# A change to a kernel

A Trainium2 kernel in raw Bass. Each change is traced through the code before it is run; then its result is given, and at the end why.

## The inputs

From the reference program:

~~~python
kernel_name = 'mk_vit_tower_postln_d1_tok_img768_r4_e30c38'
~~~

The reference program's inputs, by name, type and shape:

~~~text
x: float32 [16, 3, 96, 96]
L0_tok_W_emb: float32 [768, 192]
L0_tok_b_emb: float32 [192]
L0_tok_pos_embedding: float32 [1, 37, 192]
L0_tok_cls_token: float32 [1, 1, 192]
L0_attn_Wq: float32 [12, 192, 16]
L0_attn_Wk: float32 [12, 192, 16]
L0_attn_Wv: float32 [12, 192, 16]
L0_attn_bq: float32 [12, 16]
L0_attn_bk: float32 [12, 16]
L0_attn_bv: float32 [12, 16]
L0_attn_Wo: float32 [192, 192]
L0_attn_bo: float32 [192]
L0_ffn_Wr: float32 [192, 8]
L0_ffn_br: float32 [8]
L0_ffn_Wgu: float32 [8, 192, 384]
L0_ffn_bgu: float32 [8, 384]
L0_ffn_Wd: float32 [8, 192, 192]
L0_ffn_bd: float32 [8, 192]
~~~

## The kernel

This version passes the check below. Parts that the changes do not touch are left out, as marked.

~~~python
from contextlib import ExitStack
import concourse.bass as bass
from concourse import mybir
F32 = mybir.dt.float32
F32R = mybir.dt.float32r
BF16 = mybir.dt.bfloat16
U32 = mybir.dt.uint32
ALU = mybir.AluOpType
ACT = mybir.ActivationFunctionType
AX_X = mybir.AxisListType.X
P = 128
IMAGES, SEQ, D = 16, 37, 192
TOKENS = IMAGES * SEQ
HALF = TOKENS // 2
DB = D - P
PATCH_DIM = 768
CHUNKS = PATCH_DIM // P
HEADS, HD = 12, 16
PAIRS, MEMBERS = IMAGES // 2, 2
QG = 3
QH = HEADS // QG
VG = 4
VH = HEADS // VG
VW = 64
PAIR_TOKENS = MEMBERS * SEQ
SCORES = HEADS * SEQ
KEYS = VH * SEQ
EXPERTS, INNER = 8, 192
FT = EXPERTS * INNER // P
TILES = 5
PADDED = TILES * P
LAST = TOKENS - (TILES - 1) * P
PARTS = [(0, 2), (2, 5)]
X_RING = 4
LOTS = 6
TL = FT // LOTS
LOT_GU = TL * P
LOT = 4 * LOT_GU + TL * D
PIECES = 2 * LOTS
PIECE = LOT // 2
STAGES = 4
ATT_SCALE = 0.25
ALPHA, LIMIT, EPS = 1.702, 7.0, 1e-5
MASKED = -1e37
_COLS = [("pos_a", SEQ), ("pos_b", SEQ), ("bemb_a", 1), ("bemb_b", 1), ("cls_a", 1), ("cls_b", 1),
# ... lines 46 to 48 left out
COL = {}
_at = 0
for _name, _n in _COLS:
    COL[_name] = (_at, _at + _n)
    _at += _n
SMALL = _at
def part_range(part):
    a, b = PARTS[part]
    return a * P, min(b * P, TOKENS) - a * P
def build_program(nc, x_t, w_emb, small, w_qk, w_v, w_o, sel, w_experts, out):
    with ExitStack() as ctx:
        def sb(stack, name, shape, dt=F32):
            return stack.enter_context(nc.sbuf_tensor(name, shape, dt))
        def sem(name):
            return ctx.enter_context(nc.semaphore(name))
        sm = sb(ctx, "sm", [P, SMALL])
# ... lines 65 to 95 left out
        zeros_bf = sb(ctx, "zeros_bf", [P, 512], BF16)
        stage = sb(ctx, "stage", [P, STAGES, PIECE])
        with ExitStack() as early:
            x_hi = sb(early, "x_hi", [P, X_RING, TOKENS], F32R)
            x_lo = sb(early, "x_lo", [P, X_RING, TOKENS], F32R)
            x_raw = sb(early, "x_raw", [P, CHUNKS, TOKENS])
            we_raw = sb(early, "we_raw", [P, CHUNKS, D])
            we_sb = sb(early, "we_sb", [P, CHUNKS, 2 * D], F32R)
            sel_raw = sb(early, "sel_raw", [40, FT * P])
            wqk_raw = sb(early, "wqk_raw", [P, 2, 2, D])
            wv_raw = sb(early, "wv_raw", [P, 2, D])
        experts_hi = sb(ctx, "experts_hi", [P, LOTS, LOT], F32R)
        experts_lo = sb(ctx, "experts_lo", [P, LOTS, LOT], F32R)
        ctx_t = sb(ctx, "ctx_t", [P, 2, PADDED])
        with ExitStack() as att:
            keys = sb(att, "keys", [P, QG, PAIRS, QH, SEQ])
            values = sb(att, "values", [KEYS, MEMBERS, PAIRS, VG, VW])
            queries = sb(att, "queries", [P, QG, PAIRS, PAIR_TOKENS])
            rep = [sb(att, f"rep_{n}", [P, IMAGES, VH, SEQ], F32R) for n in ("ahi", "alo", "bst")]
            wv_hi = sb(att, "wv_hi", [P, 2, D], F32R)
            wv_lo = sb(att, "wv_lo", [P, 2, D], F32R)
            with ExitStack() as proj:
                wqk_hi = sb(proj, "wqk_hi", [P, 2, 2, QG, 3 * DB], F32R)
                wqk_lo = sb(proj, "wqk_lo", [P, 2, 2, QG, 3 * DB], F32R)
                h_ahi = sb(proj, "h_ahi", [P, TOKENS], F32R)
                h_alo = sb(proj, "h_alo", [P, TOKENS], F32R)
                h_bst = sb(proj, "h_bst", [P, TOKENS], F32R)
            shifted = sb(att, "shifted", [PAIR_TOKENS, 2, SCORES])
            expd = sb(att, "expd", [PAIR_TOKENS, 2, SCORES])
            probs = sb(att, "probs", [PAIR_TOKENS, 2, SCORES])
            probs_t = sb(att, "probs_t", [KEYS, 2, VG, PAIR_TOKENS])
            top_score = sb(att, "top_score", [PAIR_TOKENS, 2, HEADS])
            prob_sum = sb(att, "prob_sum", [PAIR_TOKENS, 2, HEADS])
            prob_inv = sb(att, "prob_inv", [PAIR_TOKENS, 2, HEADS])
            NMAX = part_range(1)[1]
            GU_RING, RING = 5, 5
            gate = sb(att, "gate", [P, GU_RING, NMAX])
# ... lines 133 to 142 left out
        bank = [ctx.enter_context(nc.psum_tensor(f"bank{i}", [P, 512], F32)) for i in range(8)]
# ... lines 144 to 150 left out
        zeros_done = sem("zeros_done")
        zero_fill = sem("zero_fill")
        pool_zero = sem("pool_zero")
        prep_done = sem("prep_done")
        const_done, const_hi_done, const_lo_done = (
            sem(n) for n in ("const_done", "const_hi_done", "const_lo_done"))
        x_hi_done, x_lo_done = sem("x_hi_done"), sem("x_lo_done")
        we_hi_done, we_lo_done = sem("we_hi_done"), sem("we_lo_done")
        emb_chunk, emb_done = sem("emb_chunk"), sem("emb_done")
        res_b_part, res_done, h_hi_done, h_lo_done = sem("res_b_part"), sem("res_done"), sem("h_hi_done"), sem("h_lo_done")
        wqk_hi_done, wqk_lo_done = sem("wqk_hi_done"), sem("wqk_lo_done")
        qk_ps, q_done, k_done = (sem(n) for n in ("qk_ps", "q_done", "k_done"))
        rep_done, v_ps, v_done = sem("rep_done"), sem("v_ps"), sem("v_done")
        scores_ps, top_done, shift_done, exp_done = (
            sem(n) for n in ("scores_ps", "top_done", "shift_done", "exp_done"))
        sum_done, inv_done, probs_done = sem("sum_done"), sem("inv_done"), sem("probs_done")
        probs_ps, probs_t_done, ctx_ps, ctx_done = (
            sem(n) for n in ("probs_ps", "probs_t_done", "ctx_ps", "ctx_done"))
        y_ps, stats_done, mv_done, std_done, rstd_done, h1_done = (
            sem(n) for n in ("y_ps", "stats_done", "mv_done", "std_done", "rstd_done", "h1_done"))
        h1t_ps, h1_hi_done, h1_lo_done = sem("h1t_ps"), sem("h1_hi_done"), sem("h1_lo_done")
# ... lines 172 to 182 left out
        y2_done, stats2_done, mv2_done, std2_done, rstd2_done, result_done = (
            sem(n) for n in ("y2_done", "stats2_done", "mv2_done", "std2_done", "rstd2_done", "result_done"))
        def col(name, rows=P):
            a, b = COL[name]
            return sm[0:rows, a:b]
        def router_weights():
            return sm[:, COL["wr_a"][0]:COL["wr_b"][1]].rearrange("d (r e) -> d r e", r=2)
        units = [(part, t) for part in range(2) for t in range(FT)]
        UNITS = len(units)
        SPREAD = (2, 2, (8, 16))
        HIDDEN = (4, 4, (8, 13, 18))
        LO = (5, 5, (9, 14, 19))
        DOWN = (6, 6, (10, 15, 20))
        def due(u, step):
            lag, first, sooner = step
            def upto(v):
                return min(UNITS, v + 1 - lag + sum(v >= c for c in sooner)) if v >= first else 0
            return range(upto(u - 1), upto(u))
        GLU_ON_DVE = 2
        LAST_STEP = UNITS + DOWN[0] - len(DOWN[2])
        FIRST_PART_DOWN = next(u for u in range(LAST_STEP) if FT - 1 in due(u, DOWN))
        def tiles_down(u):
            return sum(PARTS[part][1] - PARTS[part][0] for part, _ in units[:u + 1])
        def acc(i):
            rows = LAST if i == TILES - 1 else P
            j = i if i < 2 else 0
            return bank[DOWN_BANK[i]][0:rows, j * D:(j + 1) * D]
        def expert_weights(t, half):
            at = (t % TL) * P
            return [slice((2 * r + half) * LOT_GU + at, (2 * r + half) * LOT_GU + at + P) for r in range(2)]
        def down_weights(t):
            at = 4 * LOT_GU + (t % TL) * D
            return slice(at, at + D)
        QK_BANK = (5, 6, 7, 4, 0, 1)
        SCORES_BANK, VALUES_BANK, PROBS_BANK, CTX_BANK = (6, 7), (4, 2), 5, 3
        Y_BANK = (0, 1, 7, 5, 3)
        H1T_BANK = ((2, 0), (5, 7))
        ROUTER_BANK = (4, 5)
        GATE_BANK, UP_BANK = (0, 2), (1, 6)
        DOWN_BANK = (4, 4, 5, 7, 4)
        def spread_bank(u):
            return 7 if 3 <= u < FT and u % 2 else 3
        WARM_UP = 9
        POSITIONS = 16
        def slots(t, half):
            return t.rearrange("d (m p k) -> d p m k", m=MEMBERS, p=PAIRS)[:, 4 * half:4 * half + 4]
        def qk_bank(g, w):
            return bank[QK_BANK[2 * g + 1 - w]][:, 0:HALF].rearrange("d (p k) -> d p k", p=PAIRS)
        def by_pair(t):
            return t.rearrange("d (p m k) -> d p m k", p=PAIRS // 2, m=MEMBERS)
        block = ctx.enter_context(nc.Block())
        @block.sync
        def _(sp):
            sp.dma_start(we_raw[:, 0, :], w_emb[:, 0, :]).then_inc(we_first_in, 16)
            for c in range(CHUNKS):
                sp.dma_start(x_raw[:, c, :], x_t[:, c, :]).then_inc(x_in[c], 16)
                if c == 0:
                    sp.dma_start(we_raw[:, 1:, :], w_emb[:, 1:, :]).then_inc(we_in, 16)
            sp.dma_start(wqk_raw[:], w_qk).then_inc(wqk_in, 16)
            sp.dma_start(sm[:], small).then_inc(small_in, 16)
            sp.dma_start(wv_raw[:], w_v).then_inc(wv_in, 16)
            sp.dma_start(sel_raw[:], sel).then_inc(sel_in, 16)
            for k in range(PIECES):
                if k >= STAGES:
                    sp.wait_ge(split_done, k - STAGES + 1)
                sp.dma_start(stage[:, k % STAGES, :], w_experts[:, k // 2, k % 2 * PIECE:(k % 2 + 1) * PIECE])\
                    .then_inc(stage_in[k], 16)
                if k == STAGES - 1:
                    sp.dma_start(wo_sb[:], w_o).then_inc(wo_in, 16)
            def store(n, a, b):
                sp.dma_start(out[a * P:b * P, :].rearrange("(i t) d -> t i d", t=P), result[:, a:b, :])\
                    .then_inc(out_done[n], 16)
            sp.wait_ge(result_done, 2)
            store(0, 0, 2)
            sp.wait_ge(last_done, 1)
            sp.dma_start(out[(TILES - 1) * P:TOKENS, :], result[0:LAST, TILES - 1, :]).then_inc(out_done[1], 16)
            sp.wait_ge(result_done, 4)
            store(2, 2, 4)
            for n in range(3):
                sp.wait_ge(out_done[n], 16)
        @block.gpsimd
        def _(pool):
            pool.memset(wqk_hi[:].bitcast(F32), 0.0).then_inc(pool_zero, 1)
            for c in range(CHUNKS):
                pool.wait_ge(we_first_in if c == 0 else we_in, 16)
                pool.tensor_scalar(we_sb[:, c, 0:D], we_raw[:, c, :], 1.0, 1.0, ALU.mult, ALU.mult)\
                    .then_inc(we_hi_done, 1)
                pool.wait_ge(we_hi_done, c + 1)
                pool.tensor_tensor(we_sb[:, c, 2 * P:3 * P], we_raw[:, c, 0:P], we_sb[:, c, 0:P].bitcast(F32),
                                   ALU.subtract).then_inc(we_lo_done, 1)
                pool.tensor_tensor(we_sb[:, c, D:2 * P], we_raw[:, c, P:D], we_sb[:, c, P:D].bitcast(F32),
                                   ALU.subtract).then_inc(we_lo_done, 1)
            pool.wait_ge(wqk_in, 16)
            pool.wait_ge(pool_zero, 1)
            pool.wait_ge(zero_fill, 1)
            for r in range(2):
                for w in range(2):
                    dst = wqk_hi[:, w, r, :, DB:2 * DB]
                    src = wqk_raw[:, w, r, :].rearrange("p (g c) -> p g c", g=QG)
                    pool.tensor_scalar(dst, src, 1.0, 1.0, ALU.mult, ALU.mult).then_inc(wqk_hi_done, 1)
                    pool.wait_ge(wqk_hi_done, 2 * r + w + 1)
                    pool.tensor_tensor(wqk_lo[:, w, r, :, DB:2 * DB], src, dst.bitcast(F32),
                                       ALU.subtract).then_inc(wqk_lo_done, 1)
            pool.memset(queries[:], 0.0).then_inc(pool_zero, 1)
            needs = ((2, 0), (2, 2), (4, 4))
            for dst, src, (hi, lo) in zip(rep, (h_ahi, h_alo, h_bst), needs):
                pool.wait_ge(h_hi_done, hi)
                if lo:
                    pool.wait_ge(h_lo_done, lo)
                view = src[:].bitcast(F32).rearrange("d (s k) -> d s k", s=IMAGES)
                pool.tensor_scalar(dst[:], view.unsqueeze(2).broadcast_to([P, IMAGES, VH, SEQ]), 1.0, 1.0,
                                   ALU.mult, ALU.mult).then_inc(rep_done, 1)
            pool.wait_ge(sel_in, 16)
            pool.tensor_scalar(sel_sb[:], sel_raw[:], 1.0, 1.0, ALU.mult, ALU.mult).then_inc(sel_done, 1)
            pool.memset(ctx_t[:, :, TOKENS:PADDED], 0.0).then_inc(pool_zero, 1)
            pool.wait_ge(emb_done, 4)
            pool.wait_ge(wqk_lo_done, 4)
            pool.wait_ge(wv_lo_done, 1)
            pool.wait_ge(sel_done, 1)
            def split_lo(k):
                lot, cols = k // 2, slice(k % 2 * PIECE, (k % 2 + 1) * PIECE)
                pool.wait_ge(split_hi, k + 1)
                pool.tensor_tensor(experts_lo[:, lot, cols], stage[:, k % STAGES, :],
                                   experts_hi[:, lot, cols].bitcast(F32), ALU.subtract).then_inc(split_done, 1)
            split_lo(0)
            split_lo(1)
            for p in range(PAIRS):
# ... lines 310 to 313 left out
                pool.tensor_tensor(
                    probs[:, p % 2, :].rearrange("q (h k) -> q h k", h=HEADS),
                    expd[:, p % 2, :].rearrange("q (h k) -> q h k", h=HEADS),
                    prob_inv[:, p % 2, :].unsqueeze(2).broadcast_to([PAIR_TOKENS, HEADS, SEQ]),
                    ALU.mult).then_inc(probs_done, 1)
                if p < PAIRS - 2:
                    split_lo(p + 2)
# ... lines 321 to 339 left out
        def _(act):
            def deviations(*tiles):
                for i in tiles:
                    act.wait_ge(mv_done, i + 1)
                    act.activation(std[:, i:i + 1], mv[:, i, 1:2], ACT.Sqrt, bias=eps[:]).then_inc(std_done, 1)
            def h1_rounded(part):
                c0 = PARTS[part][0] * P
                n = (PARTS[part][1] - PARTS[part][0]) * P
                bank_a, bank_b = H1T_BANK[part]
                act.wait_ge(h1t_ps, 2 * part + 1)
                act.activation(h1_ahi[:, c0:c0 + n], bank[bank_a][:, 0:n], ACT.Copy).then_inc(h1_hi_done, 1)
                act.wait_ge(h1t_ps, 2 * part + 2)
                act.activation(h1_bst[0:DB, c0:c0 + n], bank[bank_b][0:DB, 0:n], ACT.Copy)\
                    .then_inc(h1_hi_done, 1)
            def shares(part):
                a, b = PARTS[part]
                act.wait_ge(router, 6 * part + 5)
                for k, sign in ((0, 1.0), (1, -1.0)):
                    act.activation(share[:, k, a:b], gap[:, a:b], ACT.Sigmoid, scale=sign).then_inc(share_done, 1)
            def route_rounded(part):
                a, b = PARTS[part]
                act.wait_ge(route_ps, part + 1)
                act.activation(route_st[0:EXPERTS, a * P:b * P],
                               bank[ROUTER_BANK[part]][0:EXPERTS, 0:(b - a) * P],
                               ACT.Copy).then_inc(route_hi_done, 1)
# ... lines 365 to 378 left out
            for n in range(4):
                half, res, dst = n % 2, (res_a, res_b)[n // 2], (h_ahi[:], h_bst[0:DB, :])[n // 2]
                cols = slice(half * HALF, (half + 1) * HALF)
                act.wait_ge(res_done, n + 1)
                act.activation(slots(dst, half), by_pair(res[:, cols]), ACT.Copy).then_inc(h_hi_done, 1)
            def split_hi_piece(k):
                lot, cols = k // 2, slice(k % 2 * PIECE, (k % 2 + 1) * PIECE)
                act.wait_ge(stage_in[k], 16)
                act.activation(experts_hi[:, lot, cols], stage[:, k % STAGES, :], ACT.Copy).then_inc(split_hi, 1)
            act.wait_ge(emb_done, 4)
            split_hi_piece(0)
            split_hi_piece(1)
            act.wait_ge(pool_zero, 2)
            for g in range(QG):
                act.wait_ge(qk_ps, 2 * g + 2)
                src = qk_bank(g, 0)
                for m in range(MEMBERS):
                    rows = slice(m * DB, (m + 1) * DB)
                    act.activation(queries[rows, g, :, m * SEQ:(m + 1) * SEQ], src[rows], ACT.Identity,
                                   bias=sm[rows, COL["bq"][0] + g:COL["bq"][0] + g + 1]).then_inc(q_done, 1)
            for p in range(PAIRS + 3):
                if p < PAIRS:
                    act.wait_ge(shift_done, p + 1)
                    if p >= 2:
                        act.wait_ge(probs_done, p - 1)
                    act.activation(expd[:, p % 2, :], shifted[:, p % 2, :], ACT.Exp, scale=ATT_SCALE)\
                        .then_inc(exp_done, 1)
                if 2 <= p < PAIRS + 2 and p != PAIRS:
                    q = p - 2
                    act.wait_ge(probs_ps, q + 1)
# ... lines 409 to 413 left out
                if p >= 3 and p != PAIRS:
                    q = p - 3
                    act.wait_ge(ctx_ps, q + 1)
                    for c in range(2):
                        act.activation(ctx_t[:, c, q * PAIR_TOKENS:(q + 1) * PAIR_TOKENS],
                                       bank[CTX_BANK][:, c * PAIR_TOKENS:(c + 1) * PAIR_TOKENS], ACT.Identity,
                                       bias=sm[:, COL["bv"][0] + c:COL["bv"][0] + c + 1]).then_inc(ctx_done, 1)
                if p < PAIRS - 1:
                    split_hi_piece(p + 2)
# ... lines 423 to 435 left out
            def hidden_hi(u):
                n = part_range(units[u][0])[1]
                r = u % RING
                act.wait_ge(hid_done, u + 1)
                if u >= RING:
                    act.wait_ge(down_ps, tiles_down(u - RING))
                act.activation(hid_hi[:, r, 0:n], hid[:, r, 0:n], ACT.Copy).then_inc(hid_hi_done, 1)
            for u in range(LAST_STEP):
# ... lines 444 to 462 left out
                for v in due(u, HIDDEN):
                    if v == UNITS - 2:
                        act.wait_ge(mv2_done, 2)
                        act.activation(std[:, 0:2], mv[:, 0:2, 1], ACT.Sqrt, bias=eps[:]).then_inc(std2_done, 1)
                    hidden_hi(v)
                if u == 3:
# ... lines 469 to 471 left out
            act.wait_ge(mv2_done, TILES)
            act.activation(std[:, 2:TILES], mv[:, 2:TILES, 1], ACT.Sqrt, bias=eps[:]).then_inc(std2_done, 1)
            i = TILES - 1
            act.wait_ge(shift2_done, 1)
            act.activation(result[0:LAST, i, :], acc(i), ACT.Identity, bias=shift2[0:LAST, :],
                           scale=rstd[0:LAST, i:i + 1]).then_inc(last_done, 1)
        @block.vector
        def _(dve):
            dve.memset(zeros_bf[:], 0.0).then_inc(zeros_done, 1)
            dve.memset(eps[:], EPS).then_inc(prep_done, 1)
            dve.memset(route_st[:].bitcast(F32), 0.0).then_inc(prep_done, 1)
            dve.memset(res_a[:, TOKENS:PADDED], 0.0).then_inc(prep_done, 1)
            dve.memset(res_b[:, TOKENS:PADDED], 0.0).then_inc(prep_done, 1)
            for e in range(EXPERTS):
                dve.memset(expert_ids[:, e:e + 1], float(e)).then_inc(prep_done, 1)
            dve.memset(wqk_lo[:].bitcast(F32), 0.0).then_inc(zero_fill, 1)
            dve.memset(values[:, :, :, :, VH * HD:VW], 0.0).then_inc(zero_fill, 1)
            for c in range(CHUNKS):
                dve.wait_ge(x_hi_done, c + 1)
                if c >= X_RING:
                    dve.wait_ge(emb_chunk, c - X_RING + 1)
                dve.tensor_tensor(x_lo[:, c % X_RING, :], x_raw[:, c, :], x_hi[:, c % X_RING, :].bitcast(F32),
                                  ALU.subtract).then_inc(x_lo_done, 1)
            dve.wait_ge(small_in, 16)
            for part, rows in (("a", P), ("b", DB)):
                pos, bias, cls = (col(f"{n}_{part}", rows) for n in ("pos", "bemb", "cls"))
                dve.tensor_scalar(pos[:, 1:SEQ], pos[:, 1:SEQ], bias, None, ALU.add).then_inc(prep_done, 1)
                dve.tensor_scalar(pos[:, 0:1], pos[:, 0:1], cls, None, ALU.add).then_inc(prep_done, 1)
            dve.wait_ge(prep_done, POSITIONS)
            def embedded(n):
                half, res, rows, part = n % 2, (res_a, res_b)[n // 2], (P, DB)[n // 2], "ab"[n // 2]
                dve.wait_ge(emb_done, n + 1)
                dve.tensor_tensor(
                    res[:, half * HALF:(half + 1) * HALF].rearrange("d (b k) -> d b k", k=SEQ),
                    bank[n][0:rows, 0:HALF].rearrange("d (b k) -> d b k", k=SEQ),
                    col(f"pos_{part}", rows).unsqueeze(1).broadcast_to([rows, IMAGES // 2, SEQ]),
                    ALU.add).then_inc(res_done if n < 2 else res_b_part, 1)
                if n >= 2:
                    dve.wait_ge(res_b_part, n - 1)
# ... lines 511 to 513 left out
            def rests(n):
                half, res = n % 2, (res_a, res_b)[n // 2]
                hi, lo = ((h_ahi[:], h_alo[:]), (h_bst[0:DB, :], h_bst[DB:P, :]))[n // 2]
                dve.wait_ge(res_done, n + 1)
                dve.wait_ge(h_hi_done, n + 1)
                dve.tensor_tensor(slots(lo, half), by_pair(res[:, half * HALF:(half + 1) * HALF]),
                                  slots(hi.bitcast(F32), half), ALU.subtract).then_inc(h_lo_done, 1)
            dve.wait_ge(wv_hi_done, 1)
            dve.wait_ge(we_lo_done, 2 * CHUNKS)
            dve.tensor_tensor(wv_lo[:], wv_raw[:], wv_hi[:].bitcast(F32), ALU.subtract)\
                .then_inc(wv_lo_done, 1)
            for n in range(5):
                if n < 4:
                    embedded(n)
                if n >= 1:
                    rests(n - 1)
            for g in range(QG):
                dve.wait_ge(qk_ps, 2 * g + 1)
                bias = sm[:, COL["bk"][0] + g:COL["bk"][0] + g + 1]
                for h in range(QH):
                    keep = sm[:, COL["head_mask"][0] + h:COL["head_mask"][0] + h + 1]
                    dve.tensor_scalar(keys[:, g, :, h, :], qk_bank(g, 1), bias, keep, ALU.add, ALU.mult)\
                        .then_inc(k_done, 1)
            def value_rows(p):
                dve.wait_ge(v_ps, p + 1)
                if p == 0:
                    dve.wait_ge(zero_fill, 2)
                src = bank[VALUES_BANK[p % 2]][0:KEYS, 0:MEMBERS * D].rearrange("k (s c) -> k s c", c=VH * HD)
                keep = col("value_mask", KEYS).unsqueeze(1).broadcast_to([KEYS, MEMBERS * VG, VH * HD])
                dst = values[:, :, p, :, 0:VH * HD]
                dve.tensor_tensor(dst, src.rearrange("k (m g) c -> k m g c", m=MEMBERS),
                                  keep.rearrange("k (m g) c -> k m g c", m=MEMBERS), ALU.mult)\
                    .then_inc(v_done, 1)
            def by_head(t):
                return t.rearrange("q (h k) -> q h k", h=HEADS)
            def pair_step(p):
                if p < PAIRS:
                    src = by_head(bank[SCORES_BANK[p % 2]][0:PAIR_TOKENS, 0:SCORES])
                    dve.wait_ge(scores_ps, p + 1)
                    dve.tensor_reduce(top_score[:, p % 2, :], src, AX_X, ALU.max).then_inc(top_done, 1)
                if p >= 1:
                    q = p - 1
# ... lines 556 to 558 left out
                if p < PAIRS:
# ... lines 560 to 562 left out
                    dve.tensor_tensor(by_head(shifted[:, p % 2, :]), src,
                                      top_score[:, p % 2, :].unsqueeze(2).broadcast_to([PAIR_TOKENS, HEADS, SEQ]),
                                      ALU.subtract).then_inc(shift_done, 1)
                if p >= 1:
                    dve.wait_ge(sum_done, q + 1)
# ... lines 568 to 570 left out
            def norm_stats(i):
                dve.wait_ge(y_ps, i + 1)
                dve.bn_stats(stats[:, i, :], bank[Y_BANK[i]][:, 0:D]).then_inc(stats_done, 1)
                dve.wait_ge(stats_done, i + 1)
                dve.bn_aggr(mv[:, i, :], stats[:, i, :]).then_inc(mv_done, 1)
            def norm_apply(i):
                dve.wait_ge(std_done, i + 1)
                dve.reciprocal(rstd[:, i:i + 1], std[:, i:i + 1]).then_inc(rstd_done, 1)
                dve.wait_ge(rstd_done, i + 1)
                dve.wait_ge(mv_done, i + 1)
                dve.tensor_scalar(h1[:, i, :], bank[Y_BANK[i]][:, 0:D], mv[:, i, 0:1], rstd[:, i:i + 1],
                                  ALU.subtract, ALU.mult).then_inc(h1_done, 1)
            def h1_rests(part):
                c0 = PARTS[part][0] * P
                n = (PARTS[part][1] - PARTS[part][0]) * P
                bank_a, bank_b = H1T_BANK[part]
                dve.wait_ge(h1_hi_done, 2 * part + 1)
                dve.tensor_tensor(h1_alo[:, c0:c0 + n], bank[bank_a][:, 0:n],
                                  h1_ahi[:, c0:c0 + n].bitcast(F32), ALU.subtract).then_inc(h1_lo_done, 1)
                dve.wait_ge(h1_hi_done, 2 * part + 2)
                dve.tensor_tensor(h1_bst[DB:P, c0:c0 + n], bank[bank_b][0:DB, 0:n],
                                  h1_bst[0:DB, c0:c0 + n].bitcast(F32), ALU.subtract).then_inc(h1_lo_done, 1)
            for p in range(PAIRS + 1):
                if p == 0:
# ... lines 595 to 598 left out
                if p == 2:
                    dve.tensor_scalar(bu1[:], col("bu"), 1.0, None, ALU.add).then_inc(const_lo_done, 1)
                if p == 3:
                    dve.wait_ge(const_hi_done, 2)
# ... lines 603 to 673 left out
            def route_rests(part):
                a, b = PARTS[part]
                dve.wait_ge(route_hi_done, part + 1)
                dve.tensor_tensor(route_st[32:40, a * P:b * P], bank[ROUTER_BANK[part]][0:EXPERTS, 0:(b - a) * P],
                                  route_st[0:EXPERTS, a * P:b * P].bitcast(F32), ALU.subtract)\
                    .then_inc(route_lo_done, 1)
            def gates(u):
# ... lines 681 to 694 left out
                dve.tensor_scalar(up[:, r, 0:n], bank[UP_BANK[u % 2]][:, 0:n], bu1[:, t:t + 1], LIMIT + 1.0,
                                  ALU.add, ALU.min).then_inc(up_done, 1)
            def hidden(u):
                n = part_range(units[u][0])[1]
# ... lines 699 to 709 left out
                dve.scalar_tensor_tensor(out=hid[:, r, 0:n], in0=up[:, u % GU_RING, 0:n], scalar=1.0 - LIMIT,
                                         in1=glu[:, r, 0:n], op0=ALU.max, op1=ALU.mult).then_inc(hid_done, 1)
            def hidden_lo(u):
                n = part_range(units[u][0])[1]
                r = u % RING
                dve.wait_ge(hid_hi_done, u + 1)
                if u >= RING:
                    dve.wait_ge(down_ps, tiles_down(u - RING))
                dve.tensor_tensor(hid_lo[:, r, 0:n], hid[:, r, 0:n], hid_hi[:, r, 0:n].bitcast(F32),
                                  ALU.subtract).then_inc(hid_lo_done, 1)
            def sum_h1(i):
                dve.wait_ge(down_ps, tiles_down(FT - 1))
                dve.tensor_tensor(y2[:, i, :], acc(i), h1[:, i, :], ALU.add).then_inc(y2_done, 1)
            def before_norm(i):
                return y2[:, i, :] if i < 2 else acc(i)
            def sum_stats(*tiles):
                for i in tiles:
                    rows = LAST if i == TILES - 1 else P
                    if i < 2:
                        dve.wait_ge(y2_done, i + 1)
                    else:
                        dve.wait_ge(down_ps, tiles_down(UNITS - 1) - (TILES - 1 - i))
                    dve.bn_stats(stats[0:rows, i, :], before_norm(i)).then_inc(stats2_done, 1)
                for n, i in enumerate(tiles):
                    rows = LAST if i == TILES - 1 else P
                    dve.wait_ge(stats2_done, tiles[0] + n + 1)
                    dve.bn_aggr(mv[0:rows, i, :], stats[0:rows, i, :]).then_inc(mv2_done, 1)
            def results(lot, tiles):
                a, b = PARTS[lot]
# ... lines 739 to 746 left out
                for i in tiles:
                    rows = LAST if i == TILES - 1 else P
                    dve.tensor_scalar(result[0:rows, i, :], before_norm(i), mv[0:rows, i, 0:1],
                                      rstd[0:rows, i:i + 1], ALU.subtract, ALU.mult).then_inc(result_done, 1)
            norm_stats(2)
            h1_rests(0)
# ... lines 753 to 792 left out
        def _(pe):
# ... lines 794 to 797 left out
            HI_TERMS = ((0, a_hi), (1, a_hi), (2, b_both), (3, b_both), (0, a_lo), (1, a_lo))
            LO_TERMS = ((0, a_hi), (1, a_hi), (2, b_both), (3, b_both))
            def embed(b, w, x, c, start, stop):
                half = b % 2
                return pe.matmul(bank[b][:, 0:HALF], we_sb[:, c, w],
                                 x[:, c % X_RING, half * HALF:(half + 1) * HALF], start=start, stop=stop)
            for c in range(CHUNKS - 2):
# ... lines 805 to 809 left out
                for b, w in LO_TERMS:
                    mm = embed(b, w, x_lo, c, False, False)
                mm.then_inc(emb_chunk, 1)
            pe.wait_ge(we_lo_done, 2 * CHUNKS)
            pe.wait_ge(x_hi_done, CHUNKS)
            pe.wait_ge(x_lo_done, CHUNKS)
            for out_bank in range(4):
                for c in (CHUNKS - 2, CHUNKS - 1):
                    for terms, x in ((HI_TERMS, x_hi), (LO_TERMS, x_lo)):
                        for b, w in terms:
                            if b == out_bank:
                                mm = embed(b, w, x, c, False, c == CHUNKS - 1 and x is x_lo)
                mm.then_inc(emb_done, 1)
            A_HI, A_LO, B_ALL = ((wqk_hi, 0, h_ahi), (wqk_lo, 0, h_ahi)), ((wqk_hi, 0, h_alo),), \
                ((wqk_hi, 1, h_bst), (wqk_lo, 1, h_bst))
            def query_keys(n, terms):
                g, w = n // 2, 1 - n % 2
                for m in range(MEMBERS):
                    wc = slice(DB - m * DB, DB - m * DB + P)
                    hc = slice(m * HALF, (m + 1) * HALF)
                    for wt, r, h in terms:
                        mm = pe.matmul(bank[QK_BANK[n]][:, 0:HALF], wt[:, w, r, g, wc], h[:, hc],
                                       start=(h is h_ahi and m == 0 and wt is wqk_hi),
                                       stop=(h is h_bst and m == 1 and wt is wqk_lo))
                if h is h_bst:
                    mm.then_inc(qk_ps, 1)
            EARLY = 4
            pe.wait_ge(wqk_lo_done, 2)
            pe.wait_ge(h_hi_done, 2)
            for n in range(EARLY):
                query_keys(n, A_HI)
            pe.wait_ge(h_lo_done, 2)
            for n in range(EARLY):
                query_keys(n, A_LO)
            pe.wait_ge(wqk_lo_done, 4)
            pe.wait_ge(h_hi_done, 4)
            pe.wait_ge(h_lo_done, 4)
            for n in range(2 * QG):
                if n < EARLY:
                    query_keys(n, B_ALL)
                else:
                    query_keys(n, A_HI + A_LO + B_ALL)
            def scores(p):
                ps = bank[SCORES_BANK[p % 2]]
                if p == 0:
                    pe.wait_ge(const_done, 2)
                    pe.wait_ge(q_done, 2 * QG)
                    pe.wait_ge(k_done, QG * QH)
                if p >= 2:
                    pe.wait_ge(shift_done, p - 1)
                pe.matmul(ps[0:PAIR_TOKENS, 0:SCORES].rearrange("q (h k) -> q h k", h=HEADS),
                          ident_bf[0:PAIR_TOKENS, 0:PAIR_TOKENS],
                          causal_bf[0:PAIR_TOKENS, :].unsqueeze(1).broadcast_to([PAIR_TOKENS, HEADS, SEQ]),
                          start=True, stop=False)
                for g in range(QG):
                    mm = pe.matmul(ps[0:PAIR_TOKENS, g * QH * SEQ:(g + 1) * QH * SEQ], queries[:, g, p, :],
                                   keys[:, g, p].rearrange("d h k -> d (h k)"), start=False, stop=(g == QG - 1))
                mm.then_inc(scores_ps, 1)
            def pair_values(p):
                if p == 0:
                    pe.wait_ge(rep_done, 3)
                    pe.wait_ge(wv_lo_done, 1)
                    pe.wait_ge(q_done, 2 * QG - 2)
                if p >= 2:
                    pe.wait_ge(v_done, p - 1)
                for m in range(MEMBERS):
                    terms = ((rep[0], wv_hi, 0), (rep[0], wv_lo, 0), (rep[1], wv_hi, 0),
                             (rep[2], wv_hi, 1), (rep[2], wv_lo, 1))
                    for k, (h, wt, r) in enumerate(terms):
                        mm = pe.matmul(bank[VALUES_BANK[p % 2]][0:KEYS, m * D:(m + 1) * D],
                                       h[:, m * PAIRS + p].rearrange("d v k -> d (v k)"), wt[:, r, :],
                                       start=(k == 0), stop=(k == 4))
                mm.then_inc(v_ps, 1)
            def turn(p):
                pe.wait_ge(probs_done, p + 1)
                if p >= 1:
                    pe.wait_ge(probs_t_done, p)
                for g in range(VG):
                    mm = pe.transpose(bank[PROBS_BANK][0:KEYS, g * PAIR_TOKENS:(g + 1) * PAIR_TOKENS],
                                      probs[:, p % 2, g * KEYS:(g + 1) * KEYS],
                                      sm[0:PAIR_TOKENS, COL["ident"][0]:COL["ident"][0] + PAIR_TOKENS])
                mm.then_inc(probs_ps, 1)
            def contexts(p):
                pe.wait_ge(probs_t_done, p + 1)
                pe.wait_ge(v_done, p + 1)
                if p >= 1:
                    pe.wait_ge(ctx_done, 2 * p)
                for m in range(MEMBERS):
                    for g in range(VG):
                        r0, c0 = VW * (g % 2), (g // 2) * PAIR_TOKENS + m * SEQ
                        mm = pe.matmul(bank[CTX_BANK][r0:r0 + VW, c0:c0 + SEQ], values[:, m, p, g, :],
                                       probs_t[:, p % 2, g, m * SEQ:(m + 1) * SEQ], start=True, stop=True)
                mm.then_inc(ctx_ps, 1)
            ident = col("ident")
            def project(i):
                cols = slice(i * P, (i + 1) * P)
                y = bank[Y_BANK[i]]
                pe.matmul(y[:, 0:D], ctx_t[:, 0, cols], wo_sb[:, 0, :], start=True, stop=False)
                pe.matmul(y[:, 0:D], ctx_t[:, 1, cols], wo_sb[:, 1, :], start=False, stop=False)
                pe.matmul(y[:, 0:P], res_a[:, cols], ident, start=False, stop=False)
                pe.matmul(y[:, P:D], res_b[:, cols], ident[0:DB, 0:DB], start=False, stop=True)\
                    .then_inc(y_ps, 1)
            def turn_h1(part):
                a, b = PARTS[part]
                pe.wait_ge(h1_done, b)
                for r, (c0, c1) in enumerate(((0, P), (P, D))):
                    for i in range(a, b):
                        mm = pe.transpose(bank[H1T_BANK[part][r]][0:c1 - c0, (i - a) * P:(i - a + 1) * P],
                                          h1[:, i, c0:c1], ident)
                    mm.then_inc(h1t_ps, 1)
            def router_logits(part, tiles):
                a, b = PARTS[part]
# ... lines 922 to 932 left out
                if tiles[-1] == b - 1:
                    mm.then_inc(logit_ps, 1)
            def gate_up(u):
                part, t = units[u]
# ... lines 937 to 942 left out
                for which, done, used in ((0, gate_ps, gate_done), (1, up_ps, up_done)):
# ... lines 944 to 949 left out
                    for k, (wt, w, h) in enumerate(terms):
                        mm = pe.matmul(ps, wt[:, lot, w], h[:, t0:t0 + n], start=(k == 0), stop=(k == 4))
                    mm.then_inc(done, 1)
            def routes(part):
                a, b = PARTS[part]
                pe.wait_ge(route_done, 3 * part + 3)
                for i in range(a, b):
                    mm = pe.transpose(bank[ROUTER_BANK[part]][0:EXPERTS, (i - a) * P:(i - a + 1) * P],
                                      route[:, i, :], ident)
                mm.then_inc(route_ps, 1)
            def spreads(u):
                part, t = units[u]
                t0, n = part_range(part)
                if t == 0:
                    pe.wait_ge(route_lo_done, part + 1)
                if u == 3:
                    pe.wait_ge(h1_lo_done, 4)
                before = [v for v in range(u) if spread_bank(v) == spread_bank(u)]
                if before:
                    pe.wait_ge(spread_done, before[-1] + 1)
                pe.matmul(bank[spread_bank(u)][:, 0:n], sel_sb[:, t * P:(t + 1) * P], route_st[:, t0:t0 + n],
                          start=True, stop=True).then_inc(spread_ps, 1)
            def down(u):
# ... lines 973 to 975 left out
                for i in range(a, b):
# ... lines 977 to 984 left out
                    for k, (h, wt) in enumerate(((hid_hi, experts_hi), (hid_lo, experts_hi),
                                                 (hid_hi, experts_lo))):
                        mm = pe.matmul(acc(i), h[:, u % RING, cols], wt[:, t // TL, down_weights(t)],
                                       start=False, stop=(t == FT - 1 and k == 2), skip_group_check=True)
                    mm.then_inc(down_ps, 1)
            pair_values(0)
            for p in range(PAIRS + 3):
# ... lines 992 to 1038 left out
_OUTS = [((TOKENS, D), "float32")]
def kernel(**inputs):
# ... lines 1041 to 1043 left out
    x = np.asarray(inputs["x"])
    f = {k: np.asarray(v) for k, v in inputs.items()}
    side = 6
    px = 16
    patches = x.reshape(IMAGES, 3, side, px, side, px).transpose(0, 2, 4, 1, 3, 5)
    patches = patches.reshape(IMAGES, SEQ - 1, PATCH_DIM)
    patches = np.pad(patches, ((0, 0), (1, 0), (0, 0))).reshape(TOKENS, PATCH_DIM)
    x_t = patches.T.reshape(CHUNKS, P, TOKENS).transpose(1, 0, 2)
    w_emb = f["L0_tok_W_emb"].reshape(CHUNKS, P, D).transpose(1, 0, 2)
    def a_b(w):
        return np.stack([w[:P], np.concatenate([w[P:], w[P:]])], axis=1)
    def flat(w):
        return w.transpose(1, 0, 2).reshape(D, HEADS * HD)
    w_qk = np.stack([a_b(flat(f["L0_attn_Wq"])), a_b(flat(f["L0_attn_Wk"]))], axis=1)
    w_v = a_b(flat(f["L0_attn_Wv"]))
    wo = np.zeros((P, 2, D), np.float32)
    bv = np.zeros((P, 2), np.float32)
    bv_flat = f["L0_attn_bv"].reshape(-1)
    used = VH * HD
    for g in range(VG):
        r0 = VW * (g % 2)
        wo[r0:r0 + used, g // 2] = f["L0_attn_Wo"][g * used:(g + 1) * used]
        bv[r0:r0 + used, g // 2] = bv_flat[g * used:(g + 1) * used]
    wo[used, 0] = f["L0_attn_bo"]
    bv[used, 0] = 1.0
    small = np.zeros((P, SMALL), np.float32)
    def put(name, a):
        c0, c1 = COL[name]
        small[:a.shape[0], c0:c1] = a.reshape(a.shape[0], -1)
    pos = f["L0_tok_pos_embedding"][0, :SEQ].T
    for part, rows in (("a", slice(0, P)), ("b", slice(P, D))):
# ... lines 1075 to 1087 left out
    rows = np.arange(P)
    put("head_mask", (rows[:, None] % DB // HD == np.arange(QH)).astype(np.float32))
    keys = np.arange(KEYS)
    put("value_mask", (keys[:, None] // SEQ == np.arange(VH * HD) // HD).astype(np.float32))
    queries = np.arange(PAIR_TOKENS) % SEQ
# ... lines 1093 to 1106 left out
    def lots(w):
        return w.reshape(P, LOTS, -1)
# ... lines 1109 to 1112 left out
    for name, a in (("x_t", x_t), ("w_emb", w_emb), ("small", small), ("w_qk", w_qk), ("w_v", w_v),
                    ("w_o", wo), ("sel", sel), ("w_experts", w_experts)):
        arrays[name] = np.ascontiguousarray(a)
        args.append(nc.dram_tensor(name, a.shape, mybir.dt.from_np(a.dtype), kind="ExternalInput").ap())
    args.append(nc.dram_tensor("out_0", (TOKENS, D), F32, kind="ExternalOutput").ap())
# ... lines 1118 to 1121 left out
~~~

## The check

Each version is built for the chip and then run in the instruction-level simulator with its race detector on. The run must end, and the outputs must be finite and agree with the reference within bounds. A version can fail by a data race, a semaphore race, a deadlock, NaN or inf, wrong values, a read of memory that it has not written, or a refusal by the build. The simulator fills memory that was never written with NaN and refuses most reads of bytes that still belong to an earlier tile.

## Change 1, to the kernel above

~~~diff
--- before.py
+++ after.py
@@ -102,7 +102,7 @@
             we_raw = sb(early, "we_raw", [P, CHUNKS, D])
             we_sb = sb(early, "we_sb", [P, CHUNKS, 2 * D], F32R)
             sel_raw = sb(early, "sel_raw", [40, FT * P])
-            wqk_raw = sb(early, "wqk_raw", [P, 2, 2, D])
+            wqk_raw = sb(early, "wqk_raw", [P, 2, 2 * D])
             wv_raw = sb(early, "wv_raw", [P, 2, D])
         experts_hi = sb(ctx, "experts_hi", [P, LOTS, LOT], F32R)
         experts_lo = sb(ctx, "experts_lo", [P, LOTS, LOT], F32R)
@@ -115,11 +115,12 @@
             wv_hi = sb(att, "wv_hi", [P, 2, D], F32R)
             wv_lo = sb(att, "wv_lo", [P, 2, D], F32R)
             with ExitStack() as proj:
-                wqk_hi = sb(proj, "wqk_hi", [P, 2, 2, QG, 3 * DB], F32R)
-                wqk_lo = sb(proj, "wqk_lo", [P, 2, 2, QG, 3 * DB], F32R)
+                wqk_hi = sb(proj, "wqk_hi", [P, 2, QG, 2, DB], F32R)
+                wqk_lo = sb(proj, "wqk_lo", [P, 2, QG, 2, DB], F32R)
                 h_ahi = sb(proj, "h_ahi", [P, TOKENS], F32R)
                 h_alo = sb(proj, "h_alo", [P, TOKENS], F32R)
                 h_bst = sb(proj, "h_bst", [P, TOKENS], F32R)
+                all_keys = sb(proj, "all_keys", [P, 2, PAIRS, SEQ])
             shifted = sb(att, "shifted", [PAIR_TOKENS, 2, SCORES])
             expd = sb(att, "expd", [PAIR_TOKENS, 2, SCORES])
             probs = sb(att, "probs", [PAIR_TOKENS, 2, SCORES])
@@ -159,7 +160,8 @@
         emb_chunk, emb_done = sem("emb_chunk"), sem("emb_done")
         res_b_part, res_done, h_hi_done, h_lo_done = sem("res_b_part"), sem("res_done"), sem("h_hi_done"), sem("h_lo_done")
         wqk_hi_done, wqk_lo_done = sem("wqk_hi_done"), sem("wqk_lo_done")
-        qk_ps, q_done, k_done = (sem(n) for n in ("qk_ps", "q_done", "k_done"))
+        qk_ps, q_done, k_done, all_keys_done, own_keys_done = (
+            sem(n) for n in ("qk_ps", "q_done", "k_done", "all_keys_done", "own_keys_done"))
         rep_done, v_ps, v_done = sem("rep_done"), sem("v_ps"), sem("v_done")
         scores_ps, top_done, shift_done, exp_done = (
             sem(n) for n in ("scores_ps", "top_done", "shift_done", "exp_done"))
@@ -226,8 +228,8 @@
         POSITIONS = 16
         def slots(t, half):
             return t.rearrange("d (m p k) -> d p m k", m=MEMBERS, p=PAIRS)[:, 4 * half:4 * half + 4]
-        def qk_bank(g, w):
-            return bank[QK_BANK[2 * g + 1 - w]][:, 0:HALF].rearrange("d (p k) -> d p k", p=PAIRS)
+        def qk_bank(g, m, w):
+            return bank[QK_BANK[2 * g + m]][w * DB:(w + 1) * DB, 0:HALF].rearrange("d (p k) -> d p k", p=PAIRS)
         def by_pair(t):
             return t.rearrange("d (p m k) -> d p m k", p=PAIRS // 2, m=MEMBERS)
         block = ctx.enter_context(nc.Block())
@@ -262,7 +264,7 @@
                 sp.wait_ge(out_done[n], 16)
         @block.gpsimd
         def _(pool):
-            pool.memset(wqk_hi[:].bitcast(F32), 0.0).then_inc(pool_zero, 1)
+            pool.memset(queries[:], 0.0).then_inc(pool_zero, 1)
             for c in range(CHUNKS):
                 pool.wait_ge(we_first_in if c == 0 else we_in, 16)
                 pool.tensor_scalar(we_sb[:, c, 0:D], we_raw[:, c, :], 1.0, 1.0, ALU.mult, ALU.mult)\
@@ -273,17 +275,12 @@
                 pool.tensor_tensor(we_sb[:, c, D:2 * P], we_raw[:, c, P:D], we_sb[:, c, P:D].bitcast(F32),
                                    ALU.subtract).then_inc(we_lo_done, 1)
             pool.wait_ge(wqk_in, 16)
-            pool.wait_ge(pool_zero, 1)
-            pool.wait_ge(zero_fill, 1)
             for r in range(2):
-                for w in range(2):
-                    dst = wqk_hi[:, w, r, :, DB:2 * DB]
-                    src = wqk_raw[:, w, r, :].rearrange("p (g c) -> p g c", g=QG)
-                    pool.tensor_scalar(dst, src, 1.0, 1.0, ALU.mult, ALU.mult).then_inc(wqk_hi_done, 1)
-                    pool.wait_ge(wqk_hi_done, 2 * r + w + 1)
-                    pool.tensor_tensor(wqk_lo[:, w, r, :, DB:2 * DB], src, dst.bitcast(F32),
-                                       ALU.subtract).then_inc(wqk_lo_done, 1)
-            pool.memset(queries[:], 0.0).then_inc(pool_zero, 1)
+                src = wqk_raw[:, r, :].rearrange("p (g w c) -> p g w c", g=QG, w=2)
+                pool.tensor_scalar(wqk_hi[:, r], src, 1.0, 1.0, ALU.mult, ALU.mult).then_inc(wqk_hi_done, 1)
+                pool.wait_ge(wqk_hi_done, r + 1)
+                pool.tensor_tensor(wqk_lo[:, r], src, wqk_hi[:, r].bitcast(F32),
+                                   ALU.subtract).then_inc(wqk_lo_done, 1)
             needs = ((2, 0), (2, 2), (4, 4))
             for dst, src, (hi, lo) in zip(rep, (h_ahi, h_alo, h_bst), needs):
                 pool.wait_ge(h_hi_done, hi)
@@ -296,7 +293,7 @@
             pool.tensor_scalar(sel_sb[:], sel_raw[:], 1.0, 1.0, ALU.mult, ALU.mult).then_inc(sel_done, 1)
             pool.memset(ctx_t[:, :, TOKENS:PADDED], 0.0).then_inc(pool_zero, 1)
             pool.wait_ge(emb_done, 4)
-            pool.wait_ge(wqk_lo_done, 4)
+            pool.wait_ge(wqk_lo_done, 2)
             pool.wait_ge(wv_lo_done, 1)
             pool.wait_ge(sel_done, 1)
             def split_lo(k):
@@ -388,13 +385,18 @@
             act.wait_ge(emb_done, 4)
             split_hi_piece(0)
             split_hi_piece(1)
-            act.wait_ge(pool_zero, 2)
+            act.wait_ge(pool_zero, 1)
             for g in range(QG):
-                act.wait_ge(qk_ps, 2 * g + 2)
-                src = qk_bank(g, 0)
                 for m in range(MEMBERS):
+                    act.wait_ge(qk_ps, 2 * g + m + 1)
                     rows = slice(m * DB, (m + 1) * DB)
-                    act.activation(queries[rows, g, :, m * SEQ:(m + 1) * SEQ], src[rows], ACT.Identity,
+                    if m == 0:
+                        if g >= 2:
+                            act.wait_ge(k_done, QH * (g - 1))
+                        act.activation(all_keys[rows, g % 2], qk_bank(g, m, 1), ACT.Identity,
+                                       bias=sm[rows, COL["bk"][0] + g:COL["bk"][0] + g + 1])\
+                            .then_inc(all_keys_done, 1)
+                    act.activation(queries[rows, g, :, m * SEQ:(m + 1) * SEQ], qk_bank(g, m, 0), ACT.Identity,
                                    bias=sm[rows, COL["bq"][0] + g:COL["bq"][0] + g + 1]).then_inc(q_done, 1)
             for p in range(PAIRS + 3):
                 if p < PAIRS:
@@ -484,7 +486,6 @@
             dve.memset(res_b[:, TOKENS:PADDED], 0.0).then_inc(prep_done, 1)
             for e in range(EXPERTS):
                 dve.memset(expert_ids[:, e:e + 1], float(e)).then_inc(prep_done, 1)
-            dve.memset(wqk_lo[:].bitcast(F32), 0.0).then_inc(zero_fill, 1)
             dve.memset(values[:, :, :, :, VH * HD:VW], 0.0).then_inc(zero_fill, 1)
             for c in range(CHUNKS):
                 dve.wait_ge(x_hi_done, c + 1)
@@ -528,16 +529,21 @@
                 if n >= 1:
                     rests(n - 1)
             for g in range(QG):
-                dve.wait_ge(qk_ps, 2 * g + 1)
-                bias = sm[:, COL["bk"][0] + g:COL["bk"][0] + g + 1]
+                dve.wait_ge(qk_ps, 2 * g + 2)
+                rows = slice(DB, P)
+                dve.tensor_scalar(all_keys[rows, g % 2], qk_bank(g, 1, 1),
+                                  sm[rows, COL["bk"][0] + g:COL["bk"][0] + g + 1], None, ALU.add)\
+                    .then_inc(own_keys_done, 1)
+                dve.wait_ge(all_keys_done, g + 1)
+                dve.wait_ge(own_keys_done, g + 1)
                 for h in range(QH):
                     keep = sm[:, COL["head_mask"][0] + h:COL["head_mask"][0] + h + 1]
-                    dve.tensor_scalar(keys[:, g, :, h, :], qk_bank(g, 1), bias, keep, ALU.add, ALU.mult)\
+                    dve.tensor_scalar(keys[:, g, :, h, :], all_keys[:, g % 2], keep, None, ALU.mult)\
                         .then_inc(k_done, 1)
             def value_rows(p):
                 dve.wait_ge(v_ps, p + 1)
                 if p == 0:
-                    dve.wait_ge(zero_fill, 2)
+                    dve.wait_ge(zero_fill, 1)
                 src = bank[VALUES_BANK[p % 2]][0:KEYS, 0:MEMBERS * D].rearrange("k (s c) -> k s c", c=VH * HD)
                 keep = col("value_mask", KEYS).unsqueeze(1).broadcast_to([KEYS, MEMBERS * VG, VH * HD])
                 dst = values[:, :, p, :, 0:VH * HD]
@@ -823,32 +829,29 @@
             A_HI, A_LO, B_ALL = ((wqk_hi, 0, h_ahi), (wqk_lo, 0, h_ahi)), ((wqk_hi, 0, h_alo),), \
                 ((wqk_hi, 1, h_bst), (wqk_lo, 1, h_bst))
             def query_keys(n, terms):
-                g, w = n // 2, 1 - n % 2
-                for m in range(MEMBERS):
-                    wc = slice(DB - m * DB, DB - m * DB + P)
-                    hc = slice(m * HALF, (m + 1) * HALF)
-                    for wt, r, h in terms:
-                        mm = pe.matmul(bank[QK_BANK[n]][:, 0:HALF], wt[:, w, r, g, wc], h[:, hc],
-                                       start=(h is h_ahi and m == 0 and wt is wqk_hi),
-                                       stop=(h is h_bst and m == 1 and wt is wqk_lo))
+                g, m = n // 2, n % 2
+                hc = slice(m * HALF, (m + 1) * HALF)
+                for wt, r, h in terms:
+                    mm = pe.matmul(bank[QK_BANK[n]][:, 0:HALF], wt[:, r, g].rearrange("d w c -> d (w c)"), h[:, hc],
+                                   start=(h is h_ahi and wt is wqk_hi),
+                                   stop=(h is h_bst and wt is wqk_lo))
                 if h is h_bst:
                     mm.then_inc(qk_ps, 1)
             EARLY = 4
-            pe.wait_ge(wqk_lo_done, 2)
+            pe.wait_ge(wqk_lo_done, 1)
             pe.wait_ge(h_hi_done, 2)
             for n in range(EARLY):
                 query_keys(n, A_HI)
             pe.wait_ge(h_lo_done, 2)
             for n in range(EARLY):
                 query_keys(n, A_LO)
-            pe.wait_ge(wqk_lo_done, 4)
+            for n in range(EARLY, 2 * QG):
+                query_keys(n, A_HI + A_LO)
+            pe.wait_ge(wqk_lo_done, 2)
             pe.wait_ge(h_hi_done, 4)
             pe.wait_ge(h_lo_done, 4)
             for n in range(2 * QG):
-                if n < EARLY:
-                    query_keys(n, B_ALL)
-                else:
-                    query_keys(n, A_HI + A_LO + B_ALL)
+                query_keys(n, B_ALL)
             def scores(p):
                 ps = bank[SCORES_BANK[p % 2]]
                 if p == 0:
@@ -870,6 +873,7 @@
                     pe.wait_ge(rep_done, 3)
                     pe.wait_ge(wv_lo_done, 1)
                     pe.wait_ge(q_done, 2 * QG - 2)
+                    pe.wait_ge(own_keys_done, QG - 1)
                 if p >= 2:
                     pe.wait_ge(v_done, p - 1)
                 for m in range(MEMBERS):
@@ -1054,7 +1058,8 @@
         return np.stack([w[:P], np.concatenate([w[P:], w[P:]])], axis=1)
     def flat(w):
         return w.transpose(1, 0, 2).reshape(D, HEADS * HD)
-    w_qk = np.stack([a_b(flat(f["L0_attn_Wq"])), a_b(flat(f["L0_attn_Wk"]))], axis=1)
+    by_group = [flat(f[n]).reshape(D, QG, 1, DB) for n in ("L0_attn_Wq", "L0_attn_Wk")]
+    w_qk = a_b(np.concatenate(by_group, axis=2).reshape(D, 2 * D))
     w_v = a_b(flat(f["L0_attn_Wv"]))
     wo = np.zeros((P, 2, D), np.float32)
     bv = np.zeros((P, 2), np.float32)
~~~

### Trace

1. Hunks in order.
- `wqk_raw` becomes `[P, 2, 2 * D]`, with the same bytes.
- `wqk_hi` and `wqk_lo` become `[P, 2, QG, 2, DB]`, and `all_keys` is added to the `proj` stack.
- Semaphores `all_keys_done` and `own_keys_done` are added.
- `qk_bank(g, m, w)` selects bank `QK_BANK[2g+m]`, rows `w*64`.
- Pool: the first memset is now `queries`; the `wqk` rounding is two wide steps; the later wait becomes `wqk_lo_done` 2.
- ACT: `pool_zero` 1, per-member waits, and a key copy for m = 0.
- DVE: the `wqk_lo` memset goes; key rows 64:128 are copied, then masked; the `zero_fill` wait becomes 1.
- PE: one accumulation per (g, m), an early start for n = 4, 5, and a new wait in `pair_values(0)`.
- Host: the `w_qk` layout changes.

2. Host layout against shapes. Each `by_group` item is (192, 3, 1, 64). Concatenation on axis 2 gives (192, 3, 2, 64), reshaped to (192, 384) in the order g, w, c with q first. `a_b` yields (128, 2, 384), which matches `wqk_raw`. The pool view `"p (g w c) -> p g w c"` is [128, 3, 2, 64], equal to `wqk_hi[:, r]`. In `wt[:, r, g].rearrange("d w c -> d (w c)")` columns 0:64 are q and 64:128 are k, so output rows 0:64 hold queries and 64:128 keys. `qk_bank` uses w = 0 and w = 1 the same way, so they agree.

3. Are unwritten weight bytes read now that both `wqk` zero fills are gone? `wqk_hi[:, r]` and `wqk_lo[:, r]` for r = 0, 1 cover the whole tensors. PE waits `wqk_lo_done` 1 before r = 0 and 2 before `B_ALL`. Each lo step follows `pool.wait_ge(wqk_hi_done, r + 1)`. No padding remains to be read.

4. Does the earlier `queries` memset hit live early buffers? The `early` stack closes, so later tensors reuse its addresses. Early is 9472+9472+14208+4608+9216+6144+3072+1536 = 57728 bytes. `experts_hi` and `experts_lo` take 33792 each, 67584 together, so they cover it entirely. `ctx_t`, `keys`, `values` and `queries` lie above. The memset meets no input buffer. The experts' writes over early data stay behind `emb_done` 4 on ACT, and on the pool behind `emb_done`, `wqk_lo_done` 2 (its new final value), `wv_lo_done` and `sel_done`.

5. The smaller `proj` moves what `shifted` and its followers overlay. Relative to its base: `wqk_hi` 0–3072, `wqk_lo` to 6144, `h_ahi` to 8512, `h_alo` to 10880, `h_bst` to 13248, `all_keys` to 15616. The reuse is `shifted` to 3552, `expd` to 7104, `probs` to 10656, `probs_t` to 13024, three small tensors to 13312, then `gate`. So `expd`, `probs`, `probs_t`, `top_score`, `prob_sum` and the start of `prob_inv` now lie over the h buffers.
Can the pool still be copying `h_bst` to `rep[2]` when `top_score` is written? `top_score` needs `scores_ps` 1. On PE, `pair_values(0)` precedes the loop and holds `pe.wait_ge(rep_done, 3)`, so `scores(0)` issues only after all three copies complete. PE's own h reads finished before `qk_ps` 6, hence before `q_done` 6. DVE's h reads finished before `h_lo_done` 4. `prob_inv` and `gate` overlay `all_keys`, whose last readers raise `k_done` to 12, awaited by `scores(0)`. The overlay is ordered.

6. PE start on banks 0 and 1. For n = 4, 5 the A terms now run after `h_lo_done` 2 instead of 4. Those banks held embedding output, read by `embedded(0)` and `embedded(1)`. `rests(1)` waits `res_done` 2, raised by exactly those reads, and raises `h_lo_done` to 2. The middle of `embedded` is partly left out, but the printed reads of banks 0 and 1 carry `res_done`. `embedded(2)` and `embedded(3)` use banks 2 and 3. The overwrite is safe.

7. Accumulation flags. Each n has one group in its bank. `start` is true only for (`wqk_hi`, `h_ahi`), the first term of `A_HI`; `stop` only for (`wqk_lo`, `h_bst`), the last. n = 0 gets A_HI, A_LO, B; n = 4 gets A_HI + A_LO, then B. Groups are interleaved but in different banks, so the zero regions described by the Trainium skill's PSUM page do not meet. `qk_ps` rises to n + 1 in order n = 0..5.

8. ACT and DVE trips.
- g = 0, m = 0: ACT waits `qk_ps` 1, reads bank 5 rows 64:128 into `all_keys[0:64, 0]`, then rows 0:64 into `queries`. For m = 1 it waits 2 and reads bank 6 rows 0:64.
- DVE waits `qk_ps` 2, copies bank 6 rows 64:128 into `all_keys[64:128, 0]`, then waits `all_keys_done` 1 and `own_keys_done` 1 before masking.
- g = 1 uses slot 1 with counts 2.
- g = 2: ACT waits `k_done` 4, so slot 0 has been read by the four g = 0 masks. DVE overwrites its own half after the g = 1 masks; the reads are four instructions older, and DVE's own wait for `own_keys_done` 2 at g = 1, raised by a key copy behind those reads, covers them.
No cycle arises: `k_done` 4 needs only `all_keys_done` 1 and `qk_ps` 2.

9. May ACT and DVE read bank `QK_BANK[2g+1]` together? ACT is on partitions 0–63 and DVE on 64–127. The Trainium skill's PSUM page reports the collision per bank and 32-partition quadrant, and different quadrants of one bank as clean. No shared quadrant exists.

10. Operands. The ACT key copy has input rows 64:128 in PSUM, output rows 0:64 and bias rows 0:64, all 64 long with starts on quadrant boundaries. The m = 1 query copy likewise moves 0:64 to 64:128. Shapes are [64, 8, 37] on both sides. The old code's full-width `bk` bias used rows by member, so either half is the right bias. DVE's scalar and PSUM input both start at 64. The masking has a single SBUF tensor and a scalar at partition 0.

11. Reuse of bank 4 by `pair_values(0)`. Bank 4 is g = 1, m = 1. Its readers are the fourth query copy (`q_done` 4 = `2 * QG - 2`) and DVE's second key copy (`own_keys_done` 2). Both waits are present. Banks 6 and 7 for scores wait for `q_done` 6 and `k_done` 12.

12. Counts. `zero_fill` now ends at 1 and its printed waiter asks 1. `pool_zero` ends at 2 by printed increments, and ACT asks 1, met by the `queries` memset. Some of PE's main loop is left out; whether it waits on `pool_zero` cannot be read and is not guessed.

13. Weighing. No printed line fails. The riskiest new access is the overlay of the attention buffers on `h_bst` and `all_keys`, closed by `pe.wait_ge(rep_done, 3)` and `k_done` 12; next is bank 4, closed by `own_keys_done`. The residual doubt is an unseen count on a renumbered semaphore. The forecast is a pass.

Verdict before the run: it passes the check (chance of passing: 86 in 100).

### Result

The version passed the check. It also gave the right result on a Trainium2 chip.

## Why change 1 passed

A near version failed with a data race:

~~~text
PsumBankConflict: PSUM bank conflict (core 0): PE WRITE(bank4) and the earlier DVE READ(bank4) both use PSUM bank 4, partitions 64-95, and nothing orders them: the earlier instruction is DVE instruction #41 and engine PE is only synchronized with DVE instructions through #35.
[cut]
~~~

From that version to this one:

~~~diff
--- before.py
+++ after.py
@@ -874,4 +874,5 @@
                     pe.wait_ge(wv_lo_done, 1)
                     pe.wait_ge(q_done, 2 * QG - 2)
+                    pe.wait_ge(own_keys_done, QG - 1)
                 if p >= 2:
                     pe.wait_ge(v_done, p - 1)
~~~

The place most easily broken is the reuse of PSUM bank 4. `QK_BANK` gives bank 4 to n = 3, which is now g = 1, m = 1 and holds queries in rows 0:64 and keys in rows 64:128. It therefore has two readers: ACT's fourth query copy (`q_done` 4) and DVE's second key copy, `qk_bank(g, 1, 1)`, which raises `own_keys_done` to 2. `pair_values(0)` then writes `VALUES_BANK[0]`, also bank 4, on partitions 0 to 110.

In the kernel before the change, n = 3 held group 1's queries for both members. Only ACT read them, so `pe.wait_ge(q_done, 2 * QG - 2)` was enough. Now `pe.wait_ge(own_keys_done, QG - 1)` is needed as well.

The near version lacks exactly that line. Its message names a PE write and an earlier DVE read of bank 4, partitions 64-95, with PE synchronised only through DVE #35. Instruction #41 is likely the g = 1 key copy: a count from the printed code fits if each left-out step of `embedded` issues one instruction. #35 is then the last `rests`, covered by `h_lo_done` 4.

The rule, from the Trainium skill's PSUM page and the message, is that two engines' accesses to one bank and quadrant must be ordered.

The trace in hindsight. Step 11 decided it: it names bank 4, both readers and both waits, and the near version fails exactly there. Step 13 ranked the attention overlay above it; no run shown tests that overlay without its wait.

Step 8 has two false statements. "the reads are four instructions older": the g = 1 key copy and four masks, five instructions, lie between the last g = 0 mask and the g = 2 copy. "`k_done` 4 needs only `all_keys_done` 1 and `qk_ps` 2": it also needs `own_keys_done` 1, which DVE itself raises, so no cycle follows.

Steps 6 and 12 touched left-out lines and said so, but step 6 calls them the middle of `embedded`: in the print they are its end, just before `def rests(n)`. Its conclusion does not rest on that. The pass settles step 12's doubt: no unseen wait asks for a count the renumbered semaphores fail to reach.

To carry over. When a change of layout gives a PSUM bank a second reader on another engine, check that the bank's next writer waits for that engine's reads too, with a count that covers the exact read of that bank.
